# A change to a kernel

A Trainium2 kernel in raw Bass. Each change is traced through the code before it is run; then its result is given, and at the end why.

## The inputs

From the reference program:

~~~python
kernel_name = 'mk_vit_tower_d1_tok_img768_r4_f95233'
~~~

The reference program's inputs, by name, type and shape:

~~~text
x: float32 [64, 3, 96, 96]
L0_tok_proj_w: float32 [192, 768]
L0_tok_proj_b: float32 [192]
L0_tok_cls_token: float32 [1, 1, 192]
L0_tok_pos_embedding: float32 [1, 37, 192]
L0_attn_W_lin: float32 [576, 192]
L0_attn_b_lin: float32 [576]
L0_attn_conv_w: float32 [576, 1, 3]
L0_attn_conv_b: float32 [576]
L0_attn_W_out: float32 [192, 192]
L0_attn_b_out: float32 [192]
L0_attn_h_param: float32 [2, 192, 512]
L0_attn_win_b: float32 [1, 192, 1]
L0_attn_alphas: float32 [1, 192, 1]
L0_attn_Bmat: float32 [2, 1, 192, 1]
L0_ffn_weights_in: float32 [21, 192]
L0_ffn_weights_out: float32 [21, 192]
~~~

## The kernel

This version passes the check below. Parts that the changes do not touch are left out, as marked.

~~~python
from contextlib import ExitStack
import numpy as np
import concourse.bass as bass
from concourse import mybir
F32 = mybir.dt.float32
ALU = mybir.AluOpType
ACT = mybir.ActivationFunctionType
AX_X = mybir.AxisListType.X
IMAGES = 64
CHANNELS_IN, SIDE, PATCH = 3, 96, 16
PATCHES = (SIDE // PATCH) ** 2
SEQ = PATCHES + 1
HALF_ROWS = 126
ROWS = HALF_ROWS + 1
PAIR_IMAGES = 2 * HALF_ROWS // PATCHES
TILES = -(-IMAGES * PATCHES // HALF_ROWS)
TAIL_ROWS = IMAGES * PATCHES - (TILES - 1) * HALF_ROWS
D = 192
KDIM = CHANNELS_IN * PATCH * PATCH
KCH = KDIM // 128
GROUPS = 3
DG = D // GROUPS
ORDERS = 2
ZC = (ORDERS + 1) * D
ZCH = [(c, min(128, ZC - c)) for c in range(0, ZC, 128)]
EPS = 1e-5
MAXLEN = 512
NODES = 21
TREE = 31
BATCH = 4
USLOTS = 3 * BATCH
STEPS = [list(range(t, min(t + BATCH, TILES))) for t in range(0, TILES, BATCH)]
WIDE = 1 + BATCH * HALF_ROWS
SPLIT = 3 * BATCH
GSEQ = GROUPS * SEQ
PITCH = 2 * SEQ
def run_words(channels):
    return (channels - 1) * PITCH + SEQ
BLK = 8
NBLK = DG // BLK
LOTS = [[0, 1], [2, 3], [4]]
LOT_TILES = [sum((STEPS[g] for g in lot), []) for lot in LOTS]
LOT_OF = [k for k, lot in enumerate(LOTS) for _ in lot]
def build(nc, xT, wproj, posb, wlinA, wlinB, convw, woutA, woutB, filt, fpar, lags, ident, wffi, wffo, out):
    ctx = ExitStack()
    with ctx:
        def sb(name, shape):
            return ctx.enter_context(nc.sbuf_tensor(name, shape, F32))
        def sem(name):
            return ctx.enter_context(nc.semaphore(name))
        bank = [ctx.enter_context(nc.psum_tensor(f"bank{i}", [128, 512], F32)) for i in range(8)]
# ... lines 52 to 76 left out
        ROW_G = (ORDERS + 1) * DG
        ROW = GROUPS * ROW_G
        stage = sb("stage", [128, BATCH, ROW])
        posb_sb = stage[:, 0:2].rearrange("p t d -> p (t d)")[:, 0:4 * D].rearrange("p (s a d) -> p s a d", s=2, a=2)
        VG_sb = sb("VG", [128, IMAGES * ROW_G])
        VG3 = VG_sb[0:GSEQ, :].rearrange("p (b k d) -> p b k d", k=ORDERS + 1, d=DG)
        V3 = VG3[:, :, 0, :]
        filt_sb = sb("filt_sb", [128, 2, ORDERS, PITCH])
# ... lines 85 to 90 left out
        scratch = nc.dram_tensor("filter_rows", [ORDERS, D, PITCH], F32, kind="Internal").ap()
        token_rows, v_rows, gate_rows = (
            nc.dram_tensor(name, [IMAGES * PATCHES + 1, n], F32, kind="Internal").ap()
            for name, n in (("token_rows", ROW), ("v_rows", D), ("gate_rows", ORDERS * D)))
        toep_sb = [sb(f"toep{i}_sb", [128, DG * GSEQ]) for i in range(ORDERS)]
        toep = [m[0:GSEQ, :].rearrange("p (a b) -> p a b", b=GSEQ) for m in toep_sb]
        HALF_DG = DG // 2
        strip1_sb = sb("strip1_sb", [GSEQ, run_words(HALF_DG)])
        beside = run_words(DG)
        STRIPS = [(0, 0, DG, toep_sb[1][0:GSEQ, 0:beside]),
                  (1, 0, HALF_DG, toep_sb[1][0:GSEQ, beside:beside + run_words(HALF_DG)]),
                  (1, HALF_DG, HALF_DG, strip1_sb[:, :])]
        xflat = xbuf[:, :, :].rearrange("p a b -> p (a b)")
        AHEAD = 10
        ahead_at = IMAGES * ROW_G - AHEAD * KCH * ROWS
        late_image = ahead_at // ROW_G
        def images(t):
            if t < BATCH:
                return xbuf[:, t, :]
            if t < BATCH + AHEAD:
                return VG_sb[:, ahead_at + (t - BATCH) * KCH * ROWS:ahead_at + (t - BATCH + 1) * KCH * ROWS]
            return xbuf[:, (t - AHEAD) % BATCH, :]
        def images_free(queue, t):
            if t >= BATCH + AHEAD:
                before = t - AHEAD - BATCH if t < AHEAD + 2 * BATCH else t - BATCH
                queue.wait_ge(tok_ready, before + 1)
        zflat = zc[:, 0].rearrange("p a b -> p (a b)")
        ytmp = [zflat[0:GSEQ, k * 512:(k + 1) * 512].rearrange("p (b d) -> p b d", d=BLK) for k in range(2)]
        spare = xflat[0:ROWS, 0:(BATCH + 1) * ROW].rearrange("p (t d) -> p t d", t=BATCH + 1)
        zlast = zc[:, 1].rearrange("p a b -> p (a b)")
        vTA = [zlast[:, k * WIDE:(k + 1) * WIDE] for k in range(2)]
        vTB = [zlast[:, (2 + k) * WIDE:(3 + k) * WIDE] for k in range(2)]
        n2TA, n2TB = uTA, uTB
        tflat = toep_sb[0][0:ROWS, :]
        vlast = toep_sb[0][0:GSEQ, 0:IMAGES * DG].rearrange("p (b d) -> p b d", d=DG)
        used = [IMAGES * DG]
        def part(n):
            used[0] += n
            return tflat[:, used[0] - n:used[0]]
        SHARES = TREE + TREE - 15
        act_ = [part(len(ts) * NODES).rearrange("p (t n) -> p t n", n=NODES) for ts in LOT_TILES]
        reach = [part(len(ts) * TREE).rearrange("p (t n) -> p t n", n=TREE) for ts in LOT_TILES]
        coef = [part(len(ts) * SHARES).rearrange("p (t n) -> p t n", n=SHARES) for ts in LOT_TILES]
        stay = [part(len(ts)).rearrange("p (t n) -> p t n", n=1) for ts in LOT_TILES]
        coefT = sb("coefT", [128, 2, BATCH * ROWS])
        warm = coefT[:, :, :].rearrange("p a b -> p (a b)")
        WARM_START, WARM_MOVE = 2, 4
        warm_ready = sem("warm_ready")
        w_first = [sem(f"w_first{k}") for k in range(2)]
        w_pos = sem("w_pos")
        w_rest = sem("w_rest")
        w_late = sem("w_late")
        w_filt = sem("w_filt")
        x_in = [sem(f"x_in{t}") for t in range(TILES)]
        const_ready = sem("const_ready")
        ones_ready = sem("ones_ready")
        pos_ready = sem("pos_ready")
        tok_ready = sem("tok_ready")
        h_ready = sem("h_ready")
        st_ready = sem("st_ready")
        mv_ready = sem("mv_ready")
        ve_ready = sem("ve_ready")
        rstd_ready = sem("rstd_ready")
        u_ready = sem("u_ready")
        uT_ready = sem("uT_ready")
        uT_copied = sem("uT_copied")
        z_ready = sem("z_ready")
        tap2_ready = sem("tap2_ready")
        tap1_ready = sem("tap1_ready")
        zc_ready = sem("zc_ready")
        xs_ready = sem("xs_ready")
        v_ready = sem("v_ready")
        max_ready = sem("max_ready")
        exp_ready = sem("exp_ready")
        rsum_ready = sem("rsum_ready")
        gate_ready = sem("gate_ready")
        gate_last = sem("gate_last")
        vtok_ready = sem("vtok_ready")
        written = [sem(f"written{p}") for p in range(SPLIT // 2)]
        zero_written = sem("zero_written")
        pairs_in = sem("pairs_in")
        v_written = [sem(f"v_written{k}") for k in range(2)]
        g_written = [sem(f"g_written{k}") for k in range(2)]
        v_in, g_in = sem("v_in"), sem("g_in")
        kz_ready = sem("kz_ready")
        env_exp = sem("env_exp")
        filt_step = sem("filt_step")
        norm_all = sem("norm_all")
        filt_saved = sem("filt_saved")
        toep_made = sem("toep_made")
        toep_in = [sem(f"toep_in{i}") for i in range(len(STRIPS))]
        y_ready = sem("y_ready")
        gated = sem("gated")
        v_added = sem("v_added")
        wout_ready = sem("wout_ready")
        vT_ready = sem("vT_ready")
        vT_copied = sem("vT_copied")
        o_ready = sem("o_ready")
        h2_ready = sem("h2_ready")
        st2_ready = sem("st2_ready")
        mv2_ready = sem("mv2_ready")
        ve2_ready = sem("ve2_ready")
        rstd2_ready = sem("rstd2_ready")
        n2_ready = sem("n2_ready")
        n2T_ready = sem("n2T_ready")
        n2T_copied = sem("n2T_copied")
        logit_ready = sem("logit_ready")
        gelu_ready = sem("gelu_ready")
        tree = sem("tree")
        coef_ready = sem("coef_ready")
        cT_ready = sem("cT_ready")
        cT_copied = sem("cT_copied")
        ffn_ready = sem("ffn_ready")
        signs_ready = sem("signs_ready")
        out_ready = sem("out_ready")
        stored = sem("stored")
        BACK = {1: [0], 2: [1], 3: [2, 3]}
        BLOCKS_AT = {(0, 3): [0], (0, 4): [1], (1, 0): [2], (1, 1): [3], (1, 4): [4, 5], (2, 0): [6], (2, 1): [7], (2, 4): [8]}
        LAST = len(STEPS) - 1
        V_AT = {(LAST, 0): STEPS[-2][:2], (LAST, 1): STEPS[-2][2:], (LAST, 2): STEPS[-1]}
        def back(g, c):
            return [STEPS[g][k] for k in BACK.get(c, []) if 0 <= g and k < len(STEPS[g])]
        def at(g, k):
            return STEPS[g][k:k + 1] if 0 <= g < len(STEPS) and k >= 0 else []
        def pairs_of(g):
            return list(range(STEPS[g][0] // 2, STEPS[g][-1] // 2 + 1))
        def order(g, k):
            return (k + 3) % len(ZCH) if g == LAST else k
        def columns(g):
            n = min(BATCH * HALF_ROWS, IMAGES * PATCHES - g * BATCH * HALF_ROWS)
            return slice(0 if g == 0 else 1, 1 + n), n // PATCHES
        def ahead(g, c):
            n, first, end = len(ZCH) * g + c, len(ZCH) * (LAST - 1), len(ZCH) * len(STEPS)
            if n < first:
                return [n]
            return list(range(n if n == first else n + 1, min(n + 2, end)))
        def turned_in(g, c):
            return pairs_of(g)[c - 2:c - 1] if g < len(STEPS) and c >= 2 else []
        def turned_behind(t):
            return [t // 2 - 2] if t >= 5 and t % 2 == 1 else []
        def logits_behind(t):
            return [t // BATCH - 2] if t >= 2 * BATCH and t % BATCH == 0 else []
        PAIRS = [ts[k:k + 2] for ts in STEPS for k in range(0, len(ts), 2)]
        TURNS = [list(range(s + a, min(s + b, IMAGES), 2))
                 for s in range(0, IMAGES, 2 * PAIR_IMAGES) for a, b in ((0, 8), (8, 14)) if s + a < IMAGES]
        def v_at(g, c):
            return V_AT.get((g, c), []) if g >= LAST else back(g - 1, c)
        def staged(t, n=1):
            if t == TILES - 1:
                return spare[:, BATCH:BATCH + 1]
            return (spare if t // BATCH == LAST - 1 else stage)[0:ROWS, t % BATCH:t % BATCH + n]
        def v_words(t):
            if t < SPLIT:
                return staged(t)[:, 0].rearrange("p (g k d) -> p g k d", g=GROUPS, d=DG)[:, :, 0]
            return staged(t)[:, 0, 0:D].rearrange("p (g d) -> p g d", g=GROUPS)
        def gates(t):
            if t < SPLIT:
                return staged(t)[:, 0].rearrange("p (g k d) -> p g k d", g=GROUPS, d=DG)[:, :, 1:]
            return staged(t)[:, 0, D:].rearrange("p (g a d) -> p g a d", g=GROUPS, a=ORDERS)
        def slot_free(queue, t):
            if t // BATCH == LAST - 1 or t == TILES - 1:
                queue.wait_ge(tok_ready, TILES)
            elif t >= BATCH:
                p = (t - BATCH * (1 if t < SPLIT else 2)) // 2
                queue.wait_ge(written[p], 16)
                if p == 0:
                    queue.wait_ge(zero_written, 16)
        def strips(queue, n):
            i, first, channels, dst = STRIPS[n]
            queue.wait_ge(filt_saved, 16 * 2)
            n_words = run_words(channels)
            for g in range(GROUPS):
                src = bass.AP(scratch.tensor, (i * D + g * DG + first) * PITCH, [[1, SEQ - 1], [1, n_words]])
                queue.dma_start(dst[g * SEQ:(g + 1) * SEQ - 1, :], src).then_inc(toep_in[n], 16)
            src = bass.AP(scratch.tensor, (i * D + first) * PITCH + SEQ - 1, [[DG * PITCH, GROUPS], [1, n_words]])
            queue.dma_start(dst[SEQ - 1:GSEQ:SEQ, :], src).then_inc(toep_in[n], 16)
        def f_rows(p):
            return h[:, 2 * p:min(2 * p + 2, TILES)].rearrange("p t d -> p (t d)")
        DVE_SCALES = STEPS[-1][0]
        def to_memory(queue, rows, t, n, first, signal):
            w, n_rows = rows.shape[1], TAIL_ROWS if t == TILES - 1 else HALF_ROWS
            dst = bass.AP(rows.tensor, t * HALF_ROWS * w, [[w, n_rows], [HALF_ROWS * w, n], [1, w]])
            queue.dma_start(dst, staged(t, n)[1:1 + n_rows, :, first:first + w]).then_inc(signal, 16)
        def from_memory(queue, rows, image, n, first, signal):
            w = rows.shape[1] // GROUPS
            if image + n > late_image:
                queue.wait_ge(tok_ready, BATCH + AHEAD)
            for g in range(GROUPS):
                src = bass.AP(rows.tensor, image * PATCHES * GROUPS * w + g * w,
                              [[GROUPS * w, PATCHES], [PATCHES * GROUPS * w, n], [1, w]])
                dst = VG3[g * SEQ + 1:(g + 1) * SEQ, image:image + n, first:first + w // DG]
                queue.dma_start(dst.rearrange("p b k d -> p b (k d)"), src).then_inc(signal, 16)
        def write_pair(queue, p):
            queue.wait_ge(gate_ready, 2 * p + 2)
            queue.wait_ge(vtok_ready, 2 * p + 2)
            to_memory(queue, token_rows, 2 * p, 2, 0, written[p])
        def read_pair(queue, p):
            queue.wait_ge(written[p], 16)
            from_memory(queue, token_rows, p * PAIR_IMAGES, PAIR_IMAGES, 0, pairs_in)
        def write_zero(queue):
            dst = bass.AP(token_rows.tensor, IMAGES * PATCHES * ROW, [[ROW, 1], [1, ROW]])
            queue.dma_start(dst, staged(0)[0:1, 0]).then_inc(zero_written, 16)
        def read_zero(queue):
            queue.wait_ge(zero_written, 16)
            queue.wait_ge(tok_ready, BATCH + AHEAD)
            for g in range(GROUPS):
                src = bass.AP(token_rows.tensor, IMAGES * PATCHES * ROW + g * ROW_G, [[ROW, 1], [0, IMAGES], [1, ROW_G]])
                queue.dma_start(VG3[g * SEQ:g * SEQ + 1].rearrange("p b k d -> p b (k d)"), src).then_inc(pairs_in, 16)
        PAIRS_IN = 16 * GROUPS * (SPLIT // 2 + 1)
        def f_bank(p):
            return bank[(0, 1, 4, 3)[p % 4]]
        FIRST_WALK = LOT_TILES[1][-1] - 1
        def logits_of(k):
            n = len(LOT_TILES[k])
            return bank[(3, 6, 2)[k]][0:ROWS, 0:n * NODES].rearrange("p (t n) -> p t n", n=NODES)
        def cT_bank(g):
            return bank[5 if g % 2 else 7]
        THREE = len(ZCH) * (len(STEPS) - 2)
        def z_bank(n):
            return bank[4 + n % 2] if n < THREE else bank[(0, 5, 4)[(n - THREE) % 3]]
        def v_bank(t):
            return bank[1 if t % 2 else 7]
        def xs_bank(t):
            return bank[3 if t % 2 else 6]
        def tok_bank(t):
            return bank[t % 2 if t < 2 * BATCH else 0]
        def y_block(n):
            return bank[[0, 1, 4, 5][n % 4]][0:GSEQ, :].rearrange("p (b d) -> p b d", d=BLK)
        block = ctx.enter_context(nc.Block())
        @block.sync
        def _(sp):
            sp.dma_start(wproj_sb[:, 0:KCH // 2, :], wproj[:, 0:KCH // 2]).then_inc(w_first[0], 16)
            def load(t):
                images_free(sp, t)
                sp.dma_start(images(t), xT[t]).then_inc(x_in[t], 16)
            load(0)
            sp.dma_start(wproj_sb[:, KCH // 2:, :], wproj[:, KCH // 2:]).then_inc(w_first[1], 16)
            sp.dma_start(posb_sb, posb).then_inc(w_pos, 16)
            for t in STEPS[0][1:]:
                load(t)
            for dst, src in ((ident_sb[:, :], ident), (wlinA_sb[:, :], wlinA), (wlinB_sb[:, :], wlinB),
                             (convw_sb[:, :, :], convw)):
                sp.dma_start(dst, src).then_inc(w_rest, 16)
            for t in range(BATCH, BATCH + AHEAD):
                load(t)
            sp.wait_ge(filt_step, 9)
            rows = scratch.rearrange("i r l -> r i l")
            sp.dma_start(rows[0:128], filt_sb[:, 0]).then_inc(filt_saved, 16)
            sp.dma_start(rows[128:D], filt_sb[0:64, 1]).then_inc(filt_saved, 16)
            for n in range(len(STRIPS)):
                strips(sp, n)
            for t in range(BATCH + AHEAD, 2 * BATCH + AHEAD):
                load(t)
            for dst, src in ((woutA_sb[:, :], woutA), (woutB_sb[:, :], woutB),
                             (wffi_sb[:, :, :], wffi), (wffo_sb[:, :], wffo)):
                sp.dma_start(dst, src).then_inc(w_late, 16)
            for p in range(SPLIT // 2):
                write_pair(sp, p)
                if p == 0:
                    write_zero(sp)
                else:
                    read_pair(sp, p - 1)
                if p == 1:
                    read_zero(sp)
            sp.wait_ge(vtok_ready, SPLIT + BATCH)
            to_memory(sp, v_rows, SPLIT, BATCH, 0, v_written[0])
            read_pair(sp, SPLIT // 2 - 1)
            sp.wait_ge(vtok_ready, TILES)
            to_memory(sp, v_rows, DVE_SCALES, 2, 0, v_written[1])
            to_memory(sp, v_rows, TILES - 1, 1, 0, v_written[1])
            image = DVE_SCALES // 2 * PAIR_IMAGES
            sp.wait_ge(v_written[0], 16)
            from_memory(sp, v_rows, image - 2 * PAIR_IMAGES, 2 * PAIR_IMAGES, 0, v_in)
            sp.wait_ge(v_written[1], 16 * 2)
            from_memory(sp, v_rows, image, IMAGES - image, 0, v_in)
            sp.wait_ge(gate_ready, DVE_SCALES)
            to_memory(sp, gate_rows, SPLIT, BATCH, D, g_written[0])
            sp.wait_ge(gate_last, TILES - DVE_SCALES)
            to_memory(sp, gate_rows, DVE_SCALES, 2, D, g_written[1])
            to_memory(sp, gate_rows, TILES - 1, 1, D, g_written[1])
            sp.wait_ge(g_written[0], 16)
            from_memory(sp, gate_rows, image - 2 * PAIR_IMAGES, 2 * PAIR_IMAGES, 1, g_in)
            sp.wait_ge(g_written[1], 16 * 2)
            from_memory(sp, gate_rows, image, IMAGES - image, 1, g_in)
            for p in range(len(PAIRS)):
                sp.wait_ge(out_ready, p + 1)
                ts = slice(2 * p, min(2 * p + 2, TILES))
                sp.dma_start(out[1:, ts, :], h[1:, ts, :]).then_inc(stored, 16)
                if p == 0:
                    zero = h[0:1, 0]
                    sp.dma_start(out[0:IMAGES, TILES, :],
                                 bass.AP(zero.tensor, zero.offset, [list(zero.ap[0]), [0, IMAGES], [1, D]])).then_inc(stored, 16)
            sp.wait_ge(stored, 16 * (len(PAIRS) + 1))
        @block.gpsimd
        def _(pool):
            for dst, src in ((filt_sb[:, :, :, :], filt), (fpar_sb[:, :, :], fpar), (lags_sb[:, :], lags)):
                pool.dma_start(dst, src).then_inc(w_filt, 16)
            nc.gpsimd.memset(neghalf[:, :], -0.5).then_inc(const_ready, 1)
            nc.gpsimd.memset(zc[:, :, :, :], 0.0).then_inc(const_ready, 1)
            nc.gpsimd.memset(ones_sb[:, :], 1.0).then_inc(const_ready, 1)
            def rsqrt(g, mv_sem, ve_sem, out_sem):
                ts = STEPS[g]
                pool.wait_ge(mv_sem, ts[-1] + 1)
                nc.gpsimd.tensor_scalar(vareps[:, 0:len(ts)], mv[:, ts[0]:ts[-1] + 1, 1], EPS, None,
                                        ALU.add).then_inc(ve_sem, 1)
                pool.wait_ge(ve_sem, g + 1)
                nc.gpsimd.tensor_tensor(rstd[:, ts[0]:ts[-1] + 1], vareps[:, 0:len(ts)], neghalf[:, 0:len(ts)],
                                        ALU.pow).then_inc(out_sem, 1)
            pool.wait_ge(const_ready, 3)
            rsqrt(0, mv_ready, ve_ready, rstd_ready)
            rsqrt(1, mv_ready, ve_ready, rstd_ready)
            rsqrt(2, mv_ready, ve_ready, rstd_ready)
            def softmax_scale(t):
                pool.wait_ge(exp_ready, 2 * t + 2)
                pool.wait_ge(rsum_ready, t + 1)
                for i in range(ORDERS):
                    s = gates(t)[:, :, i, :]
                    ins = nc.gpsimd.tensor_scalar(s, s, rsum[:, t, i:i + 1], None, ALU.mult)
                ins.then_inc(gate_ready, 1)
            for g in range(len(STEPS)):
                if STEPS[g][0] < DVE_SCALES:
                    for t in STEPS[g]:
                        if g + 3 < len(STEPS) and t == STEPS[g][len(STEPS[g + 3]) - 1]:
                            rsqrt(g + 3, mv_ready, ve_ready, rstd_ready)
                        softmax_scale(t)
            for p, ts in enumerate(PAIRS):
                pool.wait_ge(mv2_ready, ts[-1] + 1)
                if p >= 2:
                    pool.wait_ge(rstd2_ready, p - 1)
                ve = vareps[:, p % 2 * 2:p % 2 * 2 + len(ts)]
                nc.gpsimd.tensor_scalar(ve, mv[:, ts[0]:ts[-1] + 1, 1], EPS, None,
                                        ALU.add).then_inc(ve2_ready, 1)
                pool.wait_ge(ve2_ready, p + 1)
                nc.gpsimd.tensor_tensor(rstd[:, ts[0]:ts[-1] + 1], ve, neghalf[:, 0:len(ts)],
                                        ALU.pow).then_inc(rstd2_ready, 1)
        @block.scalar
        def _(act):
            def evac_T(src, pair, ready, copied, dstA, dstB):
                act.wait_ge(ready, pair + 1)
                half, k, n = 2 * pair // BATCH % 2, 2 * pair % BATCH, len(PAIRS[pair]) * HALF_ROWS
                lo = 1 if k else 0
                dst = slice(k * HALF_ROWS + lo, k * HALF_ROWS + 1 + n)
                nc.scalar.copy(dstA[:, half, dst], src[0:128, lo:1 + n]).then_inc(copied, 1)
                nc.scalar.copy(dstB[0:64, half, dst], src[0:64, 256 + lo:257 + n]).then_inc(copied, 1)
            act.wait_ge(w_filt, 16 * 3)
            for c in range(2):
                nc.scalar.activation(env[:, c], lags_sb[:, 0:SEQ], ACT.Exp, scale=fpar_sb[:, c, 0:1]).then_inc(env_exp, 1)
            act.wait_ge(w_rest, 16 * 4)
            act.wait_ge(const_ready, 3)
            def last_tap(g, c):
                n = len(ZCH) * g + c
                ch, (cols, _) = order(g, c), columns(g)
                m = ZCH[ch][1]
                act.wait_ge(z_ready, n + 1)
                if g >= 2 and c == 0:
                    act.wait_ge(v_ready, STEPS[g - 1][0])
                nc.scalar.activation(zc[0:m, g % 2, ch, cols], z_bank(n)[0:m, cols], ACT.Identity,
                                     bias=convw_sb[0:m, ch, 3:4], scale=convw_sb[0:m, ch, 2:3]).then_inc(tap2_ready, 1)
            def blocks(n):
                k, g = divmod(n, GROUPS)
                i, first, channels, runs = STRIPS[k]
                act.wait_ge(toep_in[k], 16 * (GROUPS + 1))
                if k:
                    act.wait_ge(toep_made, GROUPS * k)
                src = bass.AP(runs.tensor, runs.offset + SEQ - 1, [list(runs.ap[0]), [PITCH, channels], [-1, SEQ]])
                nc.scalar.activation(toep[i][:, first:first + channels, g * SEQ:(g + 1) * SEQ], src, ACT.Identity,
                                     scale=lags_sb[0:GSEQ, SEQ + g:SEQ + g + 1]).then_inc(toep_made, 1)
            def exponentials(t):
                act.wait_ge(max_ready, t + 1)
                slot_free(act, t)
                for i in range(ORDERS):
                    nc.scalar.activation(
                        gates(t)[:, :, i, :],
                        xs_bank(t)[0:ROWS, i * D:(i + 1) * D].rearrange("p (g d) -> p g d", g=GROUPS),
                        ACT.Exp, bias=nmax[:, t, i:i + 1], accum_out=esum[:, t, i:i + 1]).then_inc(exp_ready, 1)
            def u_evac(p):
                evac_T(bank[2], p, uT_ready, uT_copied, uTA, uTB)
            def load(t):
                images_free(act, t)
                act.dma_start(images(t), xT[t]).then_inc(x_in[t], 16)
            for p in pairs_of(0):
                u_evac(p)
            for g in range(len(STEPS) + 1):
# ... lines 474 to 485 left out
            def vT_evac(k):
# ... lines 487 to 490 left out
                A, B = vTA[s % 2], vTB[s % 2]
                n, first = len(TURNS[k]), 1 + k % 2 * 8 * PATCHES
                for side in range(2):
                    src = bank[k % 2][side * 64:side * 64 + 64, 0:n * GSEQ].rearrange("p (j g l) -> p g j l", g=GROUPS, l=SEQ)
                    for g, dst in enumerate((A[0:64], A[64:128], B[0:64])):
                        to = dst[:, first:first + 2 * n * PATCHES].rearrange("p (j s l) -> p s j l", s=2, l=PATCHES)[:, side]
# ... lines 497 to 499 left out
            def n2_evac(p):
                evac_T(bank[2], p, n2T_ready, n2T_copied, n2TA, n2TB)
            def gelu(k):
                act.wait_ge(signs_ready, 2 * (k + 1))
                nc.scalar.activation(act_[k], logits_of(k), ACT.Gelu).then_inc(gelu_ready, 1)
            def c_evac(g):
                act.wait_ge(cT_ready, g + 1)
                if g >= 2:
                    act.wait_ge(ffn_ready, 2 * (g - 1))
                n = len(STEPS[g]) * ROWS
                nc.scalar.copy(coefT[0:NODES, g % 2, 0:n], cT_bank(g)[0:NODES, 0:n]).then_inc(cT_copied, 1)
# ... lines 511 to 528 left out
        def _(dve):
            def tt(o, a, b, op):
                return nc.vector.tensor_tensor(o, a, b, op)
# ... lines 532 to 538 left out
            def moments(t, h_sem, st_sem, mv_sem):
                dve.wait_ge(h_sem, t + 1)
                nc.vector.bn_stats(stats[:, t % 2], h[:, t]).then_inc(st_sem, 1)
                dve.wait_ge(st_sem, t + 1)
                nc.vector.bn_aggr(mv[:, t], stats[:, t % 2]).then_inc(mv_sem, 1)
            def embed(t):
                dve.wait_ge(tok_ready, t + 1)
                tt(h[:, t], tok_bank(t)[0:ROWS, 0:D], pos_sb[:, t % 2], ALU.add).then_inc(h_ready, 1)
                moments(t, h_ready, st_ready, mv_ready)
            def normalise(ts, rstd_sem, out_sem, at_once=BATCH):
                for t in ts:
                    dve.wait_ge(rstd_sem, t // at_once + 1)
                    nc.vector.tensor_scalar(u[:, t % USLOTS], h[:, t], mv[:, t, 0:1], rstd[:, t:t + 1],
                                            ALU.subtract, ALU.mult).then_inc(out_sem, 1)
# ... lines 553 to 569 left out
            def maxima(t):
                dve.wait_ge(xs_ready, t + 1)
                nc.vector.tensor_reduce(nmax[:, t, :], xs_bank(t)[0:ROWS, 0:2 * D].rearrange("p (a d) -> p a d", a=2),
                                        AX_X, ALU.max, negate=True).then_inc(max_ready, 1)
            def v_tokens(t):
                dve.wait_ge(v_ready, t + 1)
                slot_free(dve, t)
                tt(v_words(t), v_bank(t)[0:ROWS, 0:D].rearrange("p (g d) -> p g d", g=GROUPS),
                   u[:, t % USLOTS].rearrange("p (g d) -> p g d", g=GROUPS), ALU.add).then_inc(vtok_ready, 1)
            def inverse_sums(t):
                dve.wait_ge(exp_ready, 2 * t + 2)
                nc.vector.reciprocal(rsum[:, t, :], esum[:, t, :]).then_inc(rsum_ready, 1)
            f = filt_sb[:, :, :, 0:SEQ]
            done = [0]
            def step(*made):
                for ins in made:
                    ins.then_inc(filt_step, 1)
                    done[0] += 1
                dve.wait_ge(filt_step, done[0])
            def filters_windowed():
                fa = fabs[:, :, :, 0:SEQ]
                dve.wait_ge(w_filt, 16 * 3)
                dve.wait_ge(env_exp, 2)
                step(*(nc.vector.scalar_tensor_tensor(
                    f[:, c], env[:, c, 0:SEQ].unsqueeze(1).broadcast_to([128, ORDERS, SEQ]), fpar_sb[:, c, 1:2],
                    f[:, c], ALU.add, ALU.mult) for c in range(2)))
                step(nc.vector.tensor_scalar(fa.rearrange("p c i l -> p (c i) l"),
                                             f.rearrange("p c i l -> p (c i) l"), -1.0, None, ALU.mult))
                step(tt(fa.rearrange("p c i l -> p (c i) l"), fa.rearrange("p c i l -> p (c i) l"),
                        f.rearrange("p c i l -> p (c i) l"), ALU.max))
            def filters_normed():
                dve.wait_ge(norm_all, 1)
                sums_ = bank[3][0:128, 0:ORDERS * SEQ].rearrange("p (i l) -> p i l", i=ORDERS)
                step(nc.vector.reciprocal(rnorm[:, :, 0:SEQ], sums_))
                step(*(tt(f[:, c], f[:, c], rnorm[:, :, 0:SEQ], ALU.mult) for c in range(2)))
                step(*(tt(f[:, c, :, SEQ - 1:SEQ], f[:, c, :, SEQ - 1:SEQ], fpar_sb[:, c, 2:4].unsqueeze(2), ALU.add) for c in range(2)))
            embed(0)
            filters_windowed()
            embed(1)
            filters_normed()
            for t in STEPS[0][2:]:
                embed(t)
            normalise(STEPS[0], rstd_ready, u_ready)
            for t in STEPS[1]:
                embed(t)
            for g in range(len(STEPS) + 1):
                for c in range(len(ZCH)):
                    if g < len(STEPS):
                        first_taps(g, c)
                    for t in at(g + 1, 2 * c - 2) + at(g + 1, 2 * c - 1) if c else []:
                        if t >= USLOTS:
                            dve.wait_ge(vtok_ready, t - USLOTS + 1)
                        normalise([t], rstd_ready, u_ready)
                    for t in back(g - 1, c - 1):
                        inverse_sums(t)
                        if t >= DVE_SCALES:
                            dve.wait_ge(rsum_ready, t + 1)
                            for i in range(ORDERS):
                                e = gates(t)[:, :, i, :]
                                ins = nc.vector.tensor_scalar(e, e, rsum[:, t, i:i + 1], None, ALU.mult)
                            ins.then_inc(gate_last, 1)
                    for t in back(g - 1, c):
                        maxima(t)
                    for t in v_at(g, c):
                        v_tokens(t)
                    for t in at(g + 2, c):
                        embed(t)
            dve.wait_ge(w_late, 16 * 4)
            tt(woutA_sb[:, 0:128], woutA_sb[:, 0:128], ident_sb[:, :], ALU.add).then_inc(wout_ready, 1)
            tt(woutB_sb[0:64, 128:D], woutB_sb[0:64, 128:D], ident_sb[0:64, 0:64], ALU.add).then_inc(wout_ready, 1)
            for k in range(2):
                nc.vector.memset(vTB[k][64:128, :], 0.0).then_inc(wout_ready, 1)
            dve.wait_ge(wout_ready, 4)
            for k in range(2):
                nc.vector.memset(vTB[k][64:65, :], 1.0).then_inc(wout_ready, 1)
            dve.wait_ge(pairs_in, PAIRS_IN)
            dve.wait_ge(v_in, 16 * GROUPS * 2)
            dve.wait_ge(g_in, 16 * GROUPS * 2)
            n = 0
            for i in range(ORDERS):
                for k in range(NBLK):
                    dve.wait_ge(y_ready, n + 1)
                    gate = VG3[:, :, 1 + i, k * BLK:(k + 1) * BLK]
                    v = V3[:, :, k * BLK:(k + 1) * BLK]
                    y = y_block(n)
                    tt(ytmp[n % 2], y, gate, ALU.mult).then_inc(gated, 1)
                    dve.wait_ge(gated, n + 1)
                    tt(vlast[:, :, k * BLK:(k + 1) * BLK] if i else v, v, ytmp[n % 2], ALU.add).then_inc(v_added, 1)
                    n += 1
            def residual(ts):
                for t in ts:
                    dve.wait_ge(o_ready, t + 1)
                    tt(h[:, t], bank[4 + t % 2][0:ROWS, 0:D], h[:, t], ALU.add).then_inc(h2_ready, 1)
                    moments(t, h2_ready, st2_ready, mv2_ready)
            steps = [0]
            def link(*made):
                for ins in made:
                    ins.then_inc(tree, 1)
                    steps[0] += 1
                dve.wait_ge(tree, steps[0])
            def walk(k, part):
                n, nl = len(LOT_TILES[k]), NODES - 1
                a, r, c = act_[k], reach[k], coef[k]
                def halves(m, lo, hi):
                    return m[:, :, lo:hi].rearrange("p t (m s) -> p t m s", s=2)
                def twice(m, lo, hi):
                    return m[:, :, lo:hi].unsqueeze(3).broadcast_to([ROWS, n, hi - lo, 2])
                def level(lo):
                    to = halves(r, 2 * lo + 1, 4 * lo + 3)
                    return tt(to, to, twice(r, lo, 2 * lo + 1), ALU.mult)
                if part == 0:
                    dve.wait_ge(logit_ready, k + 1)
                    inner = logits_of(k)[:, :, 0:15]
                    nc.vector.tensor_scalar(r[:, :, 2:TREE:2], inner, 0.0, None, ALU.is_gt).then_inc(signs_ready, 1)
                    nc.vector.tensor_scalar(r[:, :, 1:TREE:2], inner, 0.0, None, ALU.is_le).then_inc(signs_ready, 1)
                    dve.wait_ge(signs_ready, 2 * (k + 1))
                    link(level(1))
                elif part == 1:
                    link(level(3), nc.vector.memset(c[:, :, 0:1], 0.0))
                    link(level(7))
                elif part == 2:
                    dve.wait_ge(gelu_ready, k + 1)
                    link(tt(halves(c, 1, TREE), halves(r, 1, TREE), twice(a, 0, 15), ALU.mult),
                         tt(c[:, :, TREE:TREE + nl - 15], r[:, :, 15:nl], a[:, :, 15:nl], ALU.mult),
                         tt(c[:, :, TREE + nl - 15:SHARES], r[:, :, nl:TREE],
                            a[:, :, nl:NODES].broadcast_to([ROWS, n, TREE - nl]), ALU.mult))
                else:
                    link(nc.vector.tensor_reduce(stay[k], c[:, :, nl:SHARES], AX_X, ALU.add))
                    nc.vector.scalar_tensor_tensor(c[:, :, nl:nl + 1], a[:, :, nl:nl + 1], 5.0,
                                                   stay[k], ALU.mult, ALU.add).then_inc(coef_ready, 1)
            def rows_out(p):
                dve.wait_ge(ffn_ready, p + 1)
                tt(f_rows(p), f_bank(p)[0:ROWS, 0:len(PAIRS[p]) * D], f_rows(p), ALU.add).then_inc(out_ready, 1)
            def normalise_again(p):
                if p >= USLOTS // 2:
                    dve.wait_ge(n2T_ready, p - USLOTS // 2 + 1)
                normalise(PAIRS[p], rstd2_ready, n2_ready, 2)
# ... lines 707 to 722 left out
        def _(pe):
            mm = nc.tensor.matmul
            def warm_up(n, width=512, into=2):
                for _ in range(n):
                    mm(bank[into][:, 0:width], warm[:, 0:128], warm[:, 0:width], start=True, stop=True)
            pe.wait_ge(warm_ready, 1)
            warm_up(WARM_START)
            def embed(t):
                pe.wait_ge(x_in[t], 16)
                if t >= 2 * BATCH:
                    pe.wait_ge(h_ready, t)
                elif t >= 2:
                    pe.wait_ge(h_ready, t - 1)
                for c in range(KCH):
                    if t == 0 and c == KCH // 2:
                        pe.wait_ge(w_first[1], 16)
                    ins = mm(tok_bank(t)[0:ROWS, 0:D], images(t)[:, c * ROWS:(c + 1) * ROWS],
                             wproj_sb[:, c, :], start=(c == 0), stop=(c == KCH - 1))
                ins.then_inc(tok_ready, 1)
            def turn(p, src_sem, ready, copied):
# ... lines 743 to 745 left out
                for k in reversed(range(len(PAIRS[p]))):
                    s = u[:, PAIRS[p][k] % USLOTS, :]
                    nc.tensor.transpose(bank[2][0:128, k * HALF_ROWS:k * HALF_ROWS + ROWS], s[:, 0:128],
                                        ident_sb[0:ROWS, 0:ROWS])
                for k in reversed(range(len(PAIRS[p]))):
                    s = u[:, PAIRS[p][k] % USLOTS, :]
                    ins = nc.tensor.transpose(bank[2][0:64, 256 + k * HALF_ROWS:256 + k * HALF_ROWS + ROWS], s[:, 128:D],
                                              ident_sb[0:ROWS, 0:ROWS])
                ins.then_inc(ready, 1)
            def in_project(g, c):
                n = len(ZCH) * g + c
                (c0, m), (cols, _) = ZCH[order(g, c)], columns(g)
                pe.wait_ge(uT_copied, 2 * (pairs_of(g)[-1] + 1))
                if n == THREE:
                    pe.wait_ge(h_ready, TILES)
                elif n >= 2:
                    pe.wait_ge(zc_ready, n - 2 if n > THREE else n - 1)
                for w, src, rows, a in ((wlinA_sb, uTA, 128, True), (wlinB_sb, uTB, 128, False)):
                    ins = mm(z_bank(n)[0:m, cols], w[0:rows, c0:c0 + m], src[0:rows, g % 2, cols], start=a, stop=not a)
                ins.then_inc(z_ready, 1)
            def rows_of(t):
                return slice(t % BATCH * HALF_ROWS, t % BATCH * HALF_ROWS + ROWS)
            def turn_gates(t):
                g = t // BATCH
                pe.wait_ge(zc_ready, len(ZCH) * (g + 1))
                if t >= 2:
                    pe.wait_ge(exp_ready, 2 * (t - 1))
                for c in range(3):
                    ins = nc.tensor.transpose(xs_bank(t)[0:ROWS, c * 128:(c + 1) * 128],
                                              zc[:, g % 2, c, rows_of(t)], ident_sb[:, :])
                ins.then_inc(xs_ready, 1)
            def turn_v(t):
                g = t // BATCH
                pe.wait_ge(zc_ready, len(ZCH) * g + (2 if g == LAST else len(ZCH)))
                if t >= 2:
                    pe.wait_ge(vtok_ready, t - 1)
                nc.tensor.transpose(v_bank(t)[0:ROWS, 0:128], zc[:, g % 2, 3, rows_of(t)], ident_sb[:, :])
                nc.tensor.transpose(v_bank(t)[0:ROWS, 128:D], zc[0:64, g % 2, 4, rows_of(t)],
                                    ident_sb[0:64, 0:64]).then_inc(v_ready, 1)
            pe.wait_ge(w_first[0], 16)
            embed(0)
            embed(1)
            pe.wait_ge(filt_step, 4)
            pe.wait_ge(const_ready, 3)
            for c in range(2):
                ins = mm(bank[3][0:128, 0:ORDERS * SEQ].rearrange("p (i l) -> p i l", i=ORDERS), ones_sb[:, :],
                         fabs[:, c, :, 0:SEQ], start=(c == 0), stop=(c == 1))
            ins.then_inc(norm_all, 1)
            for t in STEPS[0][2:] + STEPS[1]:
                embed(t)
            pe.wait_ge(w_rest, 16 * 4)
            pe.wait_ge(ones_ready, 2)
            for p in range(2):
                turn(p, u_ready, uT_ready, uT_copied)
            for g in range(len(STEPS) + 1):
                for c in range(len(ZCH)):
                    for n in ahead(g, c):
                        in_project(*divmod(n, len(ZCH)))
                    for p in turned_in(g + 1, c):
                        turn(p, u_ready, uT_ready, uT_copied)
                    for t in back(g - 1, c):
                        turn_gates(t)
                    for t in v_at(g, c):
                        turn_v(t)
                    for t in at(g + 2, c):
                        embed(t)
            warm_up(WARM_MOVE)
            pe.wait_ge(pairs_in, PAIRS_IN)
            pe.wait_ge(v_in, 16 * GROUPS * 2)
            n = 0
            for i in range(ORDERS):
                pe.wait_ge(toep_made, GROUPS * (3 if i else 1))
                for k in range(NBLK):
                    if n >= 4:
                        pe.wait_ge(gated, n - 3)
                    if i:
                        pe.wait_ge(v_added, k + 1)
                    for j in range(BLK):
                        d, wide = k * BLK + j, min(2, BLK - j)
                        ins = mm(y_block(n)[:, :, j:j + wide], toep[i][:, d, :],
                                 V3[:, :, d:d + wide], start=True, stop=True)
                    ins.then_inc(y_ready, 1)
                    n += 1
            warm_up(1)
            pe.wait_ge(v_added, n)
            pe.wait_ge(wout_ready, 6)
            def v_turn(k):
                if k >= 2:
                    pe.wait_ge(vT_copied, 6 * (k - 1) + GROUPS)
                for j, image in enumerate(TURNS[k]):
                    ins = nc.tensor.transpose(bank[k % 2][0:128, j * GSEQ:(j + 1) * GSEQ],
                                              vlast[:, image:image + 2, :].rearrange("p b d -> p (b d)"),
                                              ident_sb[0:GSEQ, 0:GSEQ])
                ins.then_inc(vT_ready, 1)
            def project(t):
                s, cols = t // BATCH, rows_of(t)
                pe.wait_ge(vT_copied, 6 * (t // 2 + 1 if t < TILES - 1 else len(TURNS)) + GROUPS)
                if t >= 2:
                    pe.wait_ge(h2_ready, t - 1)
                mm(bank[4 + t % 2][0:ROWS, 0:D], vTA[s % 2][:, cols], woutA_sb[:, :], start=True, stop=False)
                mm(bank[4 + t % 2][0:ROWS, 0:D], vTB[s % 2][:, cols], woutB_sb[:, :], start=False,
                   stop=True).then_inc(o_ready, 1)
            def logits(g):
                pe.wait_ge(n2T_copied, 2 * (pairs_of(g)[-1] + 1))
                lot = LOT_OF[g]
                for t in STEPS[g]:
                    dst = logits_of(lot)[:, t - LOT_TILES[lot][0]]
                    c = t % BATCH * HALF_ROWS
                    mm(dst, n2TA[:, g % 2, c:c + ROWS], wffi_sb[:, 0, :], start=True, stop=False)
                    ins = mm(dst, n2TB[:, g % 2, c:c + ROWS], wffi_sb[:, 1, :], start=False, stop=True)
                if g == LOTS[lot][-1]:
                    ins.then_inc(logit_ready, 1)
            def c_turn(g):
                lot = LOT_OF[g]
                pe.wait_ge(coef_ready, lot + 1)
                if g == 0:
                    pe.wait_ge(h2_ready, TILES)
                if g >= 2:
                    pe.wait_ge(cT_copied, g - 1)
                for k, t in enumerate(STEPS[g]):
                    ins = nc.tensor.transpose(cT_bank(g)[0:NODES, k * ROWS:(k + 1) * ROWS],
                                              coef[lot][:, t - LOT_TILES[lot][0], 0:NODES], ident_sb[0:ROWS, 0:ROWS])
                ins.then_inc(cT_ready, 1)
            def tree_out(g):
                pe.wait_ge(cT_copied, g + 1)
                for k, p in enumerate(pairs_of(g)):
                    if p >= 4:
                        pe.wait_ge(out_ready, p - 3)
                    for m in range(len(PAIRS[p])):
                        ins = mm(f_bank(p)[0:ROWS, m * D:(m + 1) * D],
                                 coefT[:, g % 2, (2 * k + m) * ROWS:(2 * k + m + 1) * ROWS],
                                 wffo_sb[:, :], start=True, stop=True)
                    ins.then_inc(ffn_ready, 1)
            turned = 0
            v_turn(0)
            for t in range(TILES):
                if t % 2 == 0 and t // 2 + 1 < len(TURNS):
                    v_turn(t // 2 + 1)
                project(t)
                for p in turned_behind(t):
                    turn(p, n2_ready, n2T_ready, n2T_copied)
# ... lines 887 to 889 left out
            def n2_turn(p):
                turn(p, n2_ready, n2T_ready, n2T_copied)
# ... lines 892 to 906 left out
_SHAPE_OUT = [ROWS, TILES + 1, D]
def _laid_out(i):
# ... lines 909 to 938 left out
    lags[:, :SEQ] = (np.arange(SEQ, dtype=f) / f(MAXLEN - 1)).astype(f)[::-1]
    lags[:GSEQ, SEQ:] = np.arange(GSEQ)[:, None] // SEQ == np.arange(GROUPS)
    wi = np.zeros((256, NODES), f)
    wi[:D] = a["L0_ffn_weights_in"].T
# ... lines 943 to 948 left out
def kernel(**inputs):
# ... lines 950 to 953 left out
    for name, a in _laid_out(inputs).items():
        a = np.ascontiguousarray(a)
        arrays[f"in_{name}"] = a
        args.append(nc.dram_tensor(f"in_{name}", a.shape, F32, kind="ExternalInput").ap())
    out = nc.dram_tensor("out_rows", _SHAPE_OUT, F32, kind="ExternalOutput").ap()
# ... lines 959 to 964 left out
~~~

## The check

Each version is built for the chip and then run in the instruction-level simulator with its race detector on. The run must end, and the outputs must be finite and agree with the reference within bounds. A version can fail by a data race, a semaphore race, a deadlock, NaN or inf, wrong values, a read of memory that it has not written, or a refusal by the build. The simulator fills memory that was never written with NaN and refuses most reads of bytes that still belong to an earlier tile.

## Change 1, to the kernel above

~~~diff
--- before.py
+++ after.py
@@ -172,6 +172,7 @@
         v_written = [sem(f"v_written{k}") for k in range(2)]
         g_written = [sem(f"g_written{k}") for k in range(2)]
         v_in, g_in = sem("v_in"), sem("g_in")
+        pool_in = sem("pool_in")
         kz_ready = sem("kz_ready")
         env_exp = sem("env_exp")
         filt_step = sem("filt_step")
@@ -314,8 +315,9 @@
             return bank[3 if t % 2 else 6]
         def tok_bank(t):
             return bank[t % 2 if t < 2 * BATCH else 0]
+        Y_BANKS = [0, 1, 4, 5, 7, 2, 3, 6]
         def y_block(n):
-            return bank[[0, 1, 4, 5][n % 4]][0:GSEQ, :].rearrange("p (b d) -> p b d", d=BLK)
+            return bank[Y_BANKS[n % 8]][0:GSEQ, :].rearrange("p (b d) -> p b d", d=BLK)
         block = ctx.enter_context(nc.Block())
         @block.sync
         def _(sp):
@@ -363,13 +365,9 @@
             from_memory(sp, v_rows, image - 2 * PAIR_IMAGES, 2 * PAIR_IMAGES, 0, v_in)
             sp.wait_ge(v_written[1], 16 * 2)
             from_memory(sp, v_rows, image, IMAGES - image, 0, v_in)
-            sp.wait_ge(gate_ready, DVE_SCALES)
-            to_memory(sp, gate_rows, SPLIT, BATCH, D, g_written[0])
             sp.wait_ge(gate_last, TILES - DVE_SCALES)
             to_memory(sp, gate_rows, DVE_SCALES, 2, D, g_written[1])
             to_memory(sp, gate_rows, TILES - 1, 1, D, g_written[1])
-            sp.wait_ge(g_written[0], 16)
-            from_memory(sp, gate_rows, image - 2 * PAIR_IMAGES, 2 * PAIR_IMAGES, 1, g_in)
             sp.wait_ge(g_written[1], 16 * 2)
             from_memory(sp, gate_rows, image, IMAGES - image, 1, g_in)
             for p in range(len(PAIRS)):
@@ -413,6 +411,10 @@
                         if g + 3 < len(STEPS) and t == STEPS[g][len(STEPS[g + 3]) - 1]:
                             rsqrt(g + 3, mv_ready, ve_ready, rstd_ready)
                         softmax_scale(t)
+            pool.wait_ge(gate_ready, DVE_SCALES)
+            to_memory(pool, gate_rows, SPLIT, BATCH, D, g_written[0])
+            pool.wait_ge(g_written[0], 16)
+            from_memory(pool, gate_rows, SPLIT // 2 * PAIR_IMAGES, 2 * PAIR_IMAGES, 1, pool_in)
             for p, ts in enumerate(PAIRS):
                 pool.wait_ge(mv2_ready, ts[-1] + 1)
                 if p >= 2:
@@ -644,7 +646,8 @@
                 nc.vector.memset(vTB[k][64:65, :], 1.0).then_inc(wout_ready, 1)
             dve.wait_ge(pairs_in, PAIRS_IN)
             dve.wait_ge(v_in, 16 * GROUPS * 2)
-            dve.wait_ge(g_in, 16 * GROUPS * 2)
+            dve.wait_ge(pool_in, 16 * GROUPS)
+            dve.wait_ge(g_in, 16 * GROUPS)
             n = 0
             for i in range(ORDERS):
                 for k in range(NBLK):
@@ -816,8 +819,10 @@
             for i in range(ORDERS):
                 pe.wait_ge(toep_made, GROUPS * (3 if i else 1))
                 for k in range(NBLK):
-                    if n >= 4:
-                        pe.wait_ge(gated, n - 3)
+                    if n == 6:
+                        pe.wait_ge(exp_ready, 2 * TILES)
+                    if n >= 8:
+                        pe.wait_ge(gated, n - 7)
                     if i:
                         pe.wait_ge(v_added, k + 1)
                     for j in range(BLK):
@@ -826,7 +831,8 @@
                                  V3[:, :, d:d + wide], start=True, stop=True)
                     ins.then_inc(y_ready, 1)
                     n += 1
-            warm_up(1)
+            pe.wait_ge(gated, n - 7)
+            warm_up(2, into=Y_BANKS[0])
             pe.wait_ge(v_added, n)
             pe.wait_ge(wout_ready, 6)
             def v_turn(k):
~~~

### Trace

1. The hunks, in the diff's order.
- A semaphore `pool_in` is added.
- `y_block` takes its bank from `Y_BANKS = [0, 1, 4, 5, 7, 2, 3, 6]` with `n % 8`, in place of four banks.
- The sync queue loses `wait_ge(gate_ready, DVE_SCALES)`, the write of gate rows for tiles 12..15, the wait on `g_written[0]` and the read of 14 images into VG.
- The gpsimd queue gains those four after its softmax loop, with `pool_in` as the read's signal.
- DVE waits `pool_in` at 48 and `g_in` at 48, in place of `g_in` at 96.
- PE waits `exp_ready` at `2 * TILES` for n == 6, and `gated` at n-7 from n == 8.
- After the blocks, PE waits `gated` at n-7 and runs `warm_up(2, into=Y_BANKS[0])` in place of `warm_up(1)` into bank 2.

2. Constants. PATCHES is 36, SEQ 37, HALF_ROWS 126, TILES 19, PAIR_IMAGES 7, SPLIT 12 and DVE_SCALES 16. GSEQ is 111, NBLK 8 and ORDERS 2, so n runs 0..15. STEPS is 0-3, 4-7, 8-11, 12-15, 16-18, and LAST is 4. `late_image` is (12288 - 7620)//192 = 24.

3. Does the moved transfer address the same bytes? The old read began at image 56 - 14 = 42, and the new one at `SPLIT // 2 * PAIR_IMAGES` = 42. The write covers rows 12*126 = 1512 to 2015; the read begins at 42*36 = 1512 and takes 14*36 = 504 rows. They match exactly. The sync part writes from row 2016 on and reads from image 56, row 2016, so the two queues touch disjoint rows of `gate_rows`. In VG they touch images 42..55 and 56..63, also disjoint.

4. Is the pool's source ready? `softmax_scale(t)` runs on pool for steps 0..3, that is t = 0..15, with one `gate_ready` increment each, 16 in all. `pool.wait_ge(gate_ready, DVE_SCALES)` therefore waits for completion of the last scale, not merely its issue. Tiles 12..15 have t // BATCH == LAST-1, so `staged(12, 4)` is `spare[:, 0:4]`, and `gates(t)` for t >= SPLIT lies in words 192..575, the slice that `first = D`, w = 384 selects.

The old write stood behind `vtok_ready` at TILES on the sync queue, and the pool queue has no such wait. Can DVE's `v_tokens` still be writing? It writes `staged(t)[:, 0, 0:D]`, words 0..191, which the DMA does not read. Tile 18 is in spare slot 4, outside the four read. The write reads gate words only.

5. Is VG free for the pool's read? `from_memory` waits `tok_ready` at 14 when image + n > 24; 56 > 24 holds, so the images kept in VG (tiles 4..13) have been consumed. It writes k = 1, 2 on partitions g*37+1 onward. `read_zero` writes partitions g*37, and the `v_in` reads write k = 0; no byte is shared. The read of DRAM after its write stands behind `pool.wait_ge(g_written[0], 16)`, and the Trainium skill's DMA page says the full count of the first DMA's semaphore is what orders a dependent DMA. That closes on that wait.

6. Are the operands legal on the pool queue? Source and destination are SBUF and DRAM, fp32 on both sides, with no transpose and no cast. Partitions come from dim 0. The write has 126*4 = 504 runs and each read 36*14 = 504 runs; these are small.

7. Semaphore counts. `g_in` now receives only the sync read: GROUPS DMAs of 16, making 48. `pool_in` receives three pool DMAs, 48. The DVE waits ask for both full counts. `g_written[0]` is incremented by one DMA and waited on only by pool; `g_written[1]` still gets 32. No wait can be met by a partial mix.

8. What else did the removed sync waits order? The next sync write needs `gate_last` at 3, produced by DVE for tiles 16, 17, 18. It reads `stage[.., 0:2]` and spare slot 4. Neither depends on `gate_ready`. The output stores wait on `out_ready`, much later.

9. Could pool now stall in a cycle? Its new waits need its own 16 scales, its own DMA and `tok_ready` at 14. The following PAIRS loop needs `mv2_ready`, which DVE gives only after the y blocks, and those need `pool_in`, which is issued before the loop. The `rsqrt(g + 3)` calls for steps 3 and 4 precede the new lines. There is no cycle.

10. First trips of the y blocks. n = 0..3 use banks 0, 1, 4, 5 as before. n = 4 uses bank 7: earlier `v_bank` for even t, last t = 18, read by DVE. PE has waited `v_in` at 96, which sync reaches only after `vtok_ready` at 19, so that read is finished. n = 5 uses bank 2: earlier the u transposes, read by ACT in `evac_T`. `in_project` for g = 4 waits `uT_copied` at 2*(9+1) = 20, which is all copies. The warm-up into bank 2 is PE's own earlier write, in order.

11. n = 6 uses bank 3 and n = 7 bank 6, the two `xs_bank` banks. Readers are DVE `maxima` and ACT `exponentials`. `exp_ready` gets two increments per tile, 38 over 19 tiles, and each exponential first waits `max_ready` at t+1, so 38 implies that both readers are finished. Bank 3's older filter sums were read before DVE's embedding of tile 2. Does ACT need y for its last exponentials? They need `max_ready` and `slot_free` (`tok_ready` or `written[4]`), none behind a y block. The ACT loop body is partly left out; PE issues every `turn_gates` before the y blocks.

12. Reuse. n = 8 takes bank 0 from block 0 and waits `gated` >= 1; n = 12 takes bank 7 from block 4 and waits `gated` >= 5; n = 15 takes bank 6 from block 7 and waits `gated` >= 8. Each count is exactly the read of the former occupant. For i = 1 the wait `v_added` >= k+1 still covers the rewritten channels; `wide` never leaves the block of eight.

13. Does PE's longer lead expose `vlast`, which overlays `toep[0]`? DVE writes it only after `y_ready` >= 9, when all eight i = 0 blocks have completed. `ytmp` is written and read by DVE alone, in the same order as before.

14. The tail. n is 16, so PE waits `gated` >= 9: block 8, bank 0, has been read. The two warm matmuls then write bank 0. Blocks 9..15 sit in banks 1, 4, 5, 7, 2, 3, 6, untouched. Keeping the old bank 2 would have struck block 13, but `into` was changed. `v_turn(0)` overwrites bank 0 after `v_added` at 16, on the same in-order engine. Later users of banks 1 to 7 stand behind that wait too. `warm` is `coefT`, first rewritten by `c_evac` later.

15. Weighing. No printed line yields a fault. The riskiest new access is the y write into banks 3 and 6, closed by `pe.wait_ge(exp_ready, 2 * TILES)`; next is the warm-up into bank 0, closed by `pe.wait_ge(gated, n - 7)`. What remains is aliasing in left-out allocations. The forecast is a pass.

Verdict before the run: it passes the check (chance of passing: 92 in 100).

### Result

The version passed the check. It also gave the right result on a Trainium2 chip.

## Why change 1 passed

A near version failed with a data race:

~~~text
PsumBankConflict: PSUM bank conflict (core 0): PE WRITE(bank2) and the earlier DVE READ(bank2) both use PSUM bank 2, partitions 0-31, and nothing orders them: the earlier instruction is DVE instruction #265 and engine PE is only synchronized with DVE instructions through #254.
Prior Instruction I-1201 : DVE TensorTensor wait:S[y_ready]>=14 out=[dt.float32@zc_set+512:[[5050, 111], [1, 512]]] in=[dt.float32@bank2_set:[[512, 111], [1, 512]], dt.float32@VG_set+168:[[12288, 111], [192, 64], [1, 8]]] op=AluOpType.mult  update:S[gated]++1
[cut]
~~~

From that version to this one:

~~~diff
--- before.py
+++ after.py
@@ -832,5 +832,6 @@
                     ins.then_inc(y_ready, 1)
                     n += 1
-            warm_up(1)
+            pe.wait_ge(gated, n - 7)
+            warm_up(2, into=Y_BANKS[0])
             pe.wait_ge(v_added, n)
             pe.wait_ge(wout_ready, 6)
~~~

It holds because every y block that takes a bank again, and the warm-up after the last block, waits for DVE's read of the block that held that bank. With `Y_BANKS[n % 8]`, n = 8 takes bank 0 behind `gated` >= 1 and n = 15 takes bank 6 behind `gated` >= 8. The `exp_ready` wait at `2 * TILES` = 38 guards the first use of banks 3 and 6.

The easiest break is the warm-up after the loop. By default it writes bank 2, which is `Y_BANKS[5]`, the bank of block 13. The near version kept `warm_up(1)` there. Its message names DVE's `TensorTensor` waiting on `y_ready` >= 14, so n = 13, reading bank 2, against a PE write that nothing orders. PE's last waits in the loop were only `gated` >= 8 and `v_added` >= 8.

In this version n is 16, so `pe.wait_ge(gated, n - 7)` demands 9, the read of block 8, and `into=Y_BANKS[0]` sends the warm-up to that block's bank 0. Blocks 9 to 15 lie in the other seven banks. The rule comes from the message and from the Trainium skill's PSUM page: two engines must not touch one bank and quadrant unordered. The near version on the chip: not run.

The trace in hindsight. The forecast was right. Step 14 decided it: it counted `gated` >= 9, placed block 8 in bank 0 and block 13 in bank 2, and foresaw that the old warm-up bank would collide. Steps 10 to 12 closed the first use and reuse of the new banks; the counts 20, 38, 1, 5 and 8 recount correctly. Steps 9 and 11 leaned on partly left-out lines for where DVE's later work and ACT's loop stand, and step 15 left aliasing in unprinted allocations open. The simulator pass settles those doubts for the checker, and the correct chip result shows no visible harm there.

To carry over. When a rotation of PSUM banks is widened, check every other writer of the banks added, filler matmuls with a default bank included, against the wait that covers the last read of the block held there.
